# A change to a kernel

A Trainium2 kernel in Tile. Each change is traced through the code before it is run; then its result is given, and at the end why.

## The inputs

The reference program's inputs, by name, type and shape:

~~~text
x: float32 [4, 512, 256]
ctx_2048: float32 [4, 1024, 512]
mask_S_fk1: float32 [512]
mask_S_fk0: float32 [512]
L0_xattn_Wq: float32 [256, 1024]
L0_xattn_Wk: float32 [512, 1024]
L0_xattn_Wv: float32 [512, 1024]
L0_xattn_Wo: float32 [1024, 256]
L0_xattn_bo: float32 [256]
L0_xattn_token_indices_A: int32 [2]
L0_xattn_token_indices_B: int32 [2]
L1_xattn_wq: float32 [256, 256]
L1_xattn_wk: float32 [512, 64]
L1_xattn_wv: float32 [512, 64]
L1_xattn_wo: float32 [256, 256]
L1_xattn_norm_w: float32 [256]
L2_xattn_Wq: float32 [256, 1024]
L2_xattn_Wk: float32 [512, 1024]
L2_xattn_Wv: float32 [512, 1024]
L2_xattn_Wo: float32 [1024, 256]
L2_xattn_bo: float32 [256]
L2_xattn_token_indices_A: int32 [2]
L2_xattn_token_indices_B: int32 [2]
L3_xattn_Wq: float32 [256, 1024]
L3_xattn_Wk: float32 [512, 1024]
L3_xattn_Wv: float32 [512, 1024]
L3_xattn_Wo: float32 [1024, 256]
L3_xattn_bo: float32 [256]
L3_xattn_token_indices_A: int32 [2]
L3_xattn_token_indices_B: int32 [2]
~~~

## The kernel

This version passes the check below.

~~~python
from contextlib import ExitStack
import concourse.bass as bass
import concourse.tile as tile
from concourse import mybir
from concourse.masks import make_identity
from concourse._compat import with_exitstack
FP = mybir.dt.float32
BF = mybir.dt.bfloat16
I32 = mybir.dt.int32
AF = mybir.ActivationFunctionType
ALU = mybir.AluOpType
AX = mybir.AxisListType
PSUM = bass.MemoryType.PSUM
P = 128
B, S, C = 4, 512, 256
T, CT = 1024, 512
NI = S // P
NT = T // P
KC = C // P
KT = CT // P
EPS = 1e-5
SUPPRESS = 20.0
class Group:
    def __init__(self, **kw):
        self.__dict__.update(kw)
        self.masked = self.l != 1
        self.width = 64 if self.masked else 32
        self.base = 0 if self.masked else 64 * self.h
        self.rows = [slice(self.base + j * self.width, self.base + (j + 1) * self.width) for j in range(2)]
        self.name = f"{self.l}_{self.b}_{self.u}"
def units(b):
    out = []
    for l in range(4):
        for u in range(8):
            out.append(
                Group(l=l, b=b, u=u, p=u, r=u // 2, h=u % 2, first=u == 0, last=u == 7)
            )
    return out
def order():
    streams = [units(0) + units(2), units(1) + units(3)]
    at, out, ended, gq_ended = [0, 0], [], {}, -9
    def ready(s):
        if at[s] == len(streams[s]):
            return False
        g, n = streams[s][at[s]], len(out)
        if g.first and g.l > 0 and n < ended[g.l - 1, g.b] + (4 if g.l == 1 else 3):
            return False
        return not (g.first and g.l == 1 and n < gq_ended + 2)
    while any(at[s] < len(streams[s]) for s in range(2)):
        want = sorted(range(2), key=lambda s: at[s] + (8.5 if s else 0))
        s = next((s for s in want if ready(s)), None)
        if s == 1 and at[1] == 0 and at[0] < 8:
            s = None
        if s is None:
            out.append(None)
            continue
        g = streams[s][at[s]]
        if g.last:
            ended[g.l, g.b] = len(out)
            if g.l == 1:
                gq_ended = len(out)
        out.append(g)
        at[s] += 1
    return out
@with_exitstack
def kernel_body(ctx: ExitStack, tc: tile.TileContext, a: dict, out: bass.AP):
    nc = tc.nc
    def pool(name, **kw):
        return ctx.enter_context(tc.tile_pool(name=name, bufs=1, **kw))
    sb = pool("sb")
    ps = pool("ps", space=PSUM)
    def t_(shape, tag, name, bufs=1, dtype=FP):
        return sb.tile(shape, dtype, tag=tag, name=name, bufs=bufs)
    ps_all = ps.tile([P, 4, 1024], FP, tag="ps", name="ps")
    places = [0, 1, 2, 3]
    class Place:
        def __init__(self):
            self.n = places.pop(0)
            self.ap = ps_all[:, self.n, :]
        def back(self):
            places.append(self.n)
    st_all = t_([P, 2, NT + 1, 2 * S], "st", "st")
    def st_slot(n):
        return st_all[:, n // (NT + 1), n % (NT + 1), :]
    ctx.enter_context(tc.manual_schedule())
    ident = t_([P, P], "ident", "ident")
    make_identity(nc, ident)
    ones = t_([P, P], "ones", "ones")
    nc.vector.memset(ones, 1.0)
    eps = t_([P, 1], "eps", "eps")
    nc.vector.memset(eps, EPS)
    sel = t_([P, 4, 32], "sel", "sel")
    nc.vector.tensor_copy(
        sel, ident.rearrange("p (g d) -> p g d", d=32)[:, :, 16:17].to_broadcast([P, 4, 32])
    )
    def one_row(j):
        t = ident[:, j : j + 1]
        return t
    part = t_([P, 5], "part", "part")
    for n in range(3):
        nc.vector.tensor_tensor(part[:, n : n + 1], one_row(n), one_row(3 + n), ALU.add)
        nc.vector.tensor_tensor(part[:, n : n + 1], part[:, n : n + 1], one_row(64 + n), ALU.add)
        nc.vector.tensor_tensor(part[:, n : n + 1], part[:, n : n + 1], one_row(67 + n), ALU.add)
    for n in range(2):
        nc.vector.reduce_sum(part[:, 3 + n : 4 + n], ident[:, 3 * n : 3 * n + 3], axis=AX.X)
        rest = t_([P, 1], "rest", f"rest{n}")
        nc.vector.reduce_sum(rest, ident[:, 64 + 3 * n : 64 + 3 * n + 3], axis=AX.X)
        nc.vector.tensor_tensor(part[:, 3 + n : 4 + n], part[:, 3 + n : 4 + n], rest, ALU.add)
    aug_q = t_([P, S], "aug_q", "aug_q", dtype=BF)
    aug_k = {}
    def load_masks():
        def st_tile(name, shape, _n=[8]):
            _n[0] += 1
            return st_slot(_n[0])[:, 0 : shape[1]]
        m = st_tile("mask", (P, S))
        nc.vector.memset(m, 0.0)
        for j in range(2):
            for n, name in enumerate(("mask_S_fk1", "mask_S_fk0")):
                nc.sync.dma_start(
                    out=m[64 * j + 3 * n : 64 * j + 3 * n + 3, :], in_=a[name].partition_broadcast(3)
                )
        nc.vector.tensor_scalar(m, m, 1.0, SUPPRESS, ALU.subtract, ALU.mult)
        total = st_tile("mask_total", (P, S))
        nc.vector.memset(total, 0.0)
        for n in range(3):
            low = st_tile(f"mask_bf{n}", (P, S)).bitcast(BF)[:, 0:S]
            nc.vector.tensor_copy(low, m)
            wide = st_tile(f"mask_wide{n}", (P, S))
            nc.vector.tensor_copy(wide, low)
            nc.vector.scalar_tensor_tensor(
                total, wide, part[:, n : n + 1], total, ALU.mult, ALU.add
            )
            if n < 2:
                nc.vector.tensor_tensor(m, m, wide, ALU.subtract)
        nc.vector.tensor_copy(aug_q, total)
    def make_keys(l):
        idx_i = t_([P, 4], "idx_i", f"idx_i{l}", dtype=I32)
        for j, n in enumerate("AB"):
            nc.sync.dma_start(
                out=idx_i[:, 2 * j : 2 * j + 2],
                in_=a[f"L{l}_xattn_token_indices_{n}"].partition_broadcast(P),
            )
        idx = t_([P, 4], "idx", f"idx{l}")
        wrap = t_([P, 4], "wrap", f"wrap{l}")
        nc.vector.tensor_copy(idx, idx_i)
        nc.vector.tensor_scalar(wrap, idx, 0.0, float(T), ALU.is_lt, ALU.mult)
        nc.vector.tensor_tensor(idx, idx, wrap, ALU.add)
        key = st_slot(15)
        nc.gpsimd.iota(
            key, pattern=[[1, T]], base=0, channel_multiplier=0, allow_small_or_imprecise_dtypes=True
        )
        at = []
        for j in range(2):
            t = st_slot(16 + j)
            nc.vector.tensor_scalar(t, key, idx[:, 2 * j : 2 * j + 1], None, ALU.is_equal)
            nc.vector.scalar_tensor_tensor(
                t, key, idx[:, 2 * j + 1 : 2 * j + 2], t, ALU.is_equal, ALU.max
            )
            at.append(t)
        nc.vector.scalar_tensor_tensor(at[0], at[1], 0.5, at[0], ALU.is_lt, ALU.mult)
        nc.vector.tensor_scalar(at[0], at[0], part[:, 3:4], None, ALU.mult)
        aug_k[l] = t_([P, T], f"aug_k{l}", f"aug_k{l}", dtype=BF)
        nc.vector.scalar_tensor_tensor(
            aug_k[l], at[1], part[:, 4:5], at[0], ALU.mult, ALU.add
        )
    columns = {}
    def load_column(name):
        t = t_([P, KC], "col" + name, "col" + name)
        nc.sync.dma_start(out=t, in_=a[name].rearrange("(k p) -> p k", p=P))
        columns[name] = t
    xs, ctx_t = {}, {}
    def new_state(l, b):
        xs[l, b] = t_([P, KC, S], "x", f"x_{l}_{b}", bufs=5)
        return xs[l, b]
    def load_parts(b, first):
        at_slot = [-1]
        def raw_tile(name, shape):
            if not first:
                return t_(list(shape), "stage", name)
            at_slot[0] += 1
            return st_slot(at_slot[0]).rearrange("p (i c) -> p i c", i=shape[1])
        def part_x():
            raw = raw_tile(f"xraw{b}", (P, NI, C))
            nc.sync.dma_start(out=raw, in_=a["x"][b].rearrange("(i p) c -> p i c", p=P))
            def rest():
                x = new_state(0, b)
                w = Place()
                m = w.ap
                for kc in range(KC):
                    for i in range(NI):
                        nc.tensor.transpose(
                            m[:, kc * S + i * P : kc * S + (i + 1) * P],
                            raw[:, i, kc * P : (kc + 1) * P], ident,
                        )
                return lambda: (nc.scalar.copy(x, m.rearrange("p (k q) -> p k q", q=S)), w.back())
            return rest
        def part_ctx(n):
            if n == 0:
                ctx_t[b] = t_([P, KT, T], "ctx", f"ctx{b}", bufs=3)
            raw = raw_tile(f"craw_{b}_{n}", (P, 2, CT))
            nc.sync.dma_start(
                out=raw,
                in_=a["ctx_2048"][b, 2 * n * P : 2 * (n + 1) * P, :].rearrange("(t p) c -> p t c", p=P),
            )
            def rest():
                w = Place()
                m = w.ap
                for k in range(KT):
                    for i in range(2):
                        nc.tensor.transpose(
                            m[:, (2 * k + i) * P : (2 * k + i + 1) * P],
                            raw[:, i, k * P : (k + 1) * P], ident,
                        )
                def evacuate():
                    nc.scalar.copy(
                        ctx_t[b][:, :, 2 * n * P : 2 * (n + 1) * P],
                        m.rearrange("p (k q) -> p k q", q=2 * P),
                    )
                    w.back()
                return evacuate
            return rest
        return [lambda n=n: part_ctx(n) for n in range(4)] + [part_x]
    def w_tile(g, n, kk, bufs):
        return t_([P, kk, P], f"w{n}", f"w{n}_{g.name}", bufs=bufs)
    def load_k(g):
        if g.masked or g.first:
            g.wk = load_kv(g, "k")
    def load_kv(g, n):
        w = w_tile(g, n, KT, 2)
        if g.masked:
            nc.sync.dma_start(
                out=w,
                in_=a[f"L{g.l}_xattn_W{n}"][:, g.p * P : (g.p + 1) * P].rearrange("(k p) c -> p k c", p=P),
            )
        else:
            nc.gpsimd.memset(w, 0.0)
            for k in range(KT):
                nc.sync.dma_start(
                    out=w[:, k, :].rearrange("p (g d) -> p g d", d=32)[:, :, 0:16],
                    in_=a[f"L1_xattn_w{n}"][k * P : (k + 1) * P, :].rearrange("p (g d) -> p g d", d=16),
                )
        return w
    def load_qvo(g):
        if g.masked or g.first:
            g.wv = load_kv(g, "v")
        if g.masked:
            cols = slice(g.p * P, (g.p + 1) * P)
            g.wq = w_tile(g, "q", KC, 2)
            nc.sync.dma_start(
                out=g.wq, in_=a[f"L{g.l}_xattn_Wq"][:, cols].rearrange("(k p) c -> p k c", p=P)
            )
            g.wo = t_([P, C], "wo", f"wo_{g.name}", bufs=5)
            nc.sync.dma_start(out=g.wo, in_=a[f"L{g.l}_xattn_Wo"][cols, :])
        elif g.h == 0:
            g.wq = w_tile(g, "q", KC, 2)
            nc.gpsimd.memset(g.wq, 0.0)
            for k in range(KC):
                nc.sync.dma_start(
                    out=g.wq[:, k, :].rearrange("p (g d) -> p g d", d=32)[:, :, 0:16],
                    in_=a["L1_xattn_wq"][k * P : (k + 1) * P, :].rearrange(
                        "p (g r d) -> p g r d", r=4, d=16
                    )[:, :, g.r, :],
                )
        else:
            g.wo = t_([P, C], "wo", f"wo_{g.name}", bufs=5)
            nc.gpsimd.memset(g.wo, 0.0)
            for i in range(4):
                at = 64 * i + 16 * g.r
                nc.sync.dma_start(out=g.wo[32 * i : 32 * i + 16, :], in_=a["L1_xattn_wo"][at : at + 16, :])
    gq = {}
    def k_half(g, n):
        if n == 0:
            g.kt = t_([P, T], "kt" if g.masked else "kt1", f"kt_{g.name}", bufs=2 if g.masked else 1)
        w = Place()
        m = w.ap[:, 0:512]
        for k in range(KT):
            nc.tensor.matmul(
                m, lhsT=g.wk[:, k, :], rhs=ctx_t[g.b][:, k, n * 512 : (n + 1) * 512],
                start=(k == 0), stop=(k == KT - 1),
            )
        return lambda: (nc.scalar.copy(g.kt[:, n * 512 : (n + 1) * 512], m), w.back())
    def v_half(g, n):
        if n == 0:
            g.v = t_([P, NT, P], "v" if g.masked else "v1", f"v_{g.name}", bufs=2 if g.masked else 1)
        w = Place()
        m = w.ap[:, 0:512]
        for t in range(4):
            for k in range(KT):
                nc.tensor.matmul(
                    m[:, t * P : (t + 1) * P],
                    lhsT=ctx_t[g.b][:, k, (4 * n + t) * P : (4 * n + t + 1) * P], rhs=g.wv[:, k, :],
                    start=(k == 0), stop=(k == KT - 1),
                )
        def evacuate():
            nc.scalar.copy(g.v[:, 4 * n : 4 * n + 4, :], m.rearrange("p (t q) -> p t q", q=P))
            w.back()
            if not g.masked:
                v = g.v.rearrange("p t (g d) -> p t g d", d=32)
                nc.vector.memset(v[:, 4 * n : 4 * n + 4, :, 16:17], 1.0)
        return evacuate
    def project_q(g):
        g.qt = t_([P, S], "qt" if g.masked else "qt1", f"qt_{g.name}", bufs=2 if g.masked else 1)
        x = xs[g.l, g.b] if g.masked else gq[g.b, "xn"]
        w = Place()
        m = w.ap[:, 0:S]
        for k in range(KC):
            nc.tensor.matmul(m, lhsT=g.wq[:, k, :], rhs=x[:, k, :], start=(k == 0), stop=(k == KC - 1))
        return lambda: (nc.scalar.mul(g.qt, m, 0.125 if g.masked else 0.25), w.back())
    def reciprocal_rows(out_, in_, room):
        turned = room[:, 0:S]
        short = t_([P, S // 32, 1], "short", f"short{len(turns)}")
        turns.append(0)
        nc.vector.transpose(turned, in_)
        nc.vector.reciprocal(short, turned.rearrange("p (c r) -> p c r", r=32)[:, :, 0:1])
        nc.vector.transpose(
            out_.rearrange("p (c r) -> p c r", r=32), short.to_broadcast([P, S // 32, 32])
        )
    turns = []
    def norm_square(b):
        gq[b, "xn"] = t_([P, KC, S], "xn", f"xn{b}")
        nc.scalar.activation(gq[b, "xn"], xs[1, b], AF.Square)
    def rms_norm(b, room):
        x, xn, nw = xs[1, b], gq[b, "xn"], columns["L1_xattn_norm_w"]
        w = Place()
        m = w.ap[:, 0:S]
        for k in range(KC):
            nc.tensor.matmul(m, lhsT=ones, rhs=xn[:, k, :], start=(k == 0), stop=(k == KC - 1))
        def evacuate():
            inv = t_([P, S], "stage", f"inv{b}")
            nc.scalar.activation(inv, m, AF.Sqrt, bias=eps, scale=1.0 / C)
            w.back()
            reciprocal_rows(inv, inv, room)
            for k in range(KC):
                nc.vector.scalar_tensor_tensor(
                    xn[:, k, :], x[:, k, :], nw[:, k : k + 1], inv, ALU.mult, ALU.mult
                )
        return evacuate
    def scores(g):
        g.st = [st_slot((NT + 1) * g.ring + t) for t in range(NT)]
        g.mx = st_slot((NT + 1) * g.ring + NT)
        for t in range(NT):
            w = Place()
            m = w.ap
            keys = slice(t * P, (t + 1) * P)
            for j in range(2):
                nc.tensor.matmul(
                    m[:, j * S : (j + 1) * S], lhsT=g.kt[g.rows[j], keys], rhs=g.qt[g.rows[j], :],
                    start=True, stop=not g.masked,
                )
            if g.masked:
                for j in range(2):
                    nc.tensor.matmul(
                        m[:, j * S : (j + 1) * S], lhsT=aug_k[g.l][g.rows[j], keys],
                        rhs=aug_q[g.rows[j], :], start=False, stop=True,
                    )
            if not g.masked and t in (2, 5):
                nc.vector.tensor_copy(g.st[t], m)
            else:
                nc.scalar.copy(g.st[t], m)
            w.back()
            if t:
                nc.vector.tensor_tensor(g.mx, g.st[0] if t == 1 else g.mx, g.st[t], ALU.max)
    def attend(g, blocks=range(NT)):
        if blocks[0] == 0:
            g.place = Place()
            g.po, g.psum = g.place.ap[:, 0:S], g.place.ap[:, S : 2 * S]
        for t in blocks:
            for j in range(2):
                nc.tensor.matmul(
                    g.po[g.rows[j], :], lhsT=g.v[:, t, g.rows[j]], rhs=g.st[t][:, j * S : (j + 1) * S],
                    start=(t == 0), stop=(t == NT - 1),
                )
    def keep_out(g):
        half = slice(g.base, g.base + 64)
        if g.h == 0:
            gq[g.b, "o"] = t_([P, S], "o1", f"o1_{g.name}")
        nc.scalar.copy(gq[g.b, "o"][half, :], g.po[half, :])
        if g.h == 0:
            g.place.back()
    def sums(g):
        if g.masked:
            for j in range(2):
                nc.tensor.matmul(
                    g.psum[g.rows[j], :], lhsT=ones[:, 0:64], rhs=g.acc[:, j * S : (j + 1) * S],
                    start=True, stop=True,
                )
        else:
            nc.tensor.matmul(
                g.psum, lhsT=sel.rearrange("p g d -> p (g d)"), rhs=gq[g.b, "o"], start=True, stop=True
            )
    def max_rows(g):
        w = Place()
        m = w.ap
        for n in range(2 * NI):
            nc.tensor.transpose(m[:, n * P : (n + 1) * P], g.mx[:, n * P : (n + 1) * P], ident)
        g.mcol = t_([P, 2 * NI], "mcol", f"mcol_{g.name}", bufs=2)
        nc.vector.tensor_reduce(g.mcol, m.rearrange("p (n k) -> p n k", k=P), AX.X, ALU.max)
        w.back()
    def max_everywhere(g):
        g.mb_place = Place()
        g.mb = g.mb_place.ap
        for n in range(2 * NI):
            nc.tensor.transpose(
                g.mb[:, n * P : (n + 1) * P], g.mcol[:, n : n + 1].to_broadcast([P, P]), ident
            )
    def exponentials(g, t):
        st = g.st[t]
        nc.vector.tensor_tensor(st, st, g.mb, ALU.subtract)
        if t == NT - 1:
            g.mb_place.back()
        nc.scalar.activation(st, st, AF.Exp)
        if not g.masked or t == 0:
            return
        g.acc = g.mx
        if t < g.now:
            running_sum(g, t)
    def running_sum(g, t):
        nc.gpsimd.tensor_tensor(g.acc, g.st[0] if t == 1 else g.acc, g.st[t], ALU.add)
    def rest_of_sum(g, behind):
        if g.now < NT:
            gate = t_([P, 1], "gate", f"gate_{g.name}")
            nc.gpsimd.tensor_copy(gate, behind.mx[:, 0:1])
        for t in range(g.now, NT):
            running_sum(g, t)
    def normalise(g):
        if not g.masked and g.h == 0:
            return
        g.ot = t_([P, S], "ot", f"ot_{g.name}")
        reciprocal_rows(g.ot, g.psum, g.mx)
        nc.vector.tensor_tensor(g.ot, g.po if g.masked else gq[g.b, "o"], g.ot, ALU.mult)
        g.place.back()
    def project_out(g):
        if not g.masked and g.h == 0:
            return
        x, acc = xs[g.l, g.b], xs.get((g.l + 1, g.b))
        opens = acc is None
        if opens:
            acc = new_state(g.l + 1, g.b)
        w = Place()
        m = w.ap
        for k in range(KC):
            nc.tensor.matmul(
                m[:, k * S : (k + 1) * S], lhsT=g.wo[:, k * P : (k + 1) * P], rhs=g.ot,
                start=True, stop=True,
            )
        y = m.rearrange("p (k q) -> p k q", q=S)
        if opens and g.masked:
            bo = columns[f"L{g.l}_xattn_bo"]
            for k in range(KC):
                nc.vector.scalar_tensor_tensor(
                    acc[:, k, :], y[:, k, :], bo[:, k : k + 1], x[:, k, :], ALU.add, ALU.add
                )
        else:
            nc.vector.tensor_tensor(acc, y, x if opens else acc, ALU.add)
        w.back()
    def store(b):
        x = xs[4, b]
        o = t_([P, NI, C], "stage", f"out{b}")
        w = Place()
        m = w.ap
        for i in range(NI):
            for k in range(KC):
                nc.tensor.transpose(
                    m[:, i * C + k * P : i * C + (k + 1) * P], x[:, k, i * P : (i + 1) * P], ident
                )
        nc.scalar.copy(o, m.rearrange("p (i c) -> p i c", c=C))
        w.back()
        nc.sync.dma_start(out=out[b].rearrange("(i p) c -> p i c", p=P), in_=o)
    groups = order()
    place = {(g.l, g.b, g.u): n for n, g in enumerate(groups) if g is not None}
    def at(n):
        return groups[n] if 0 <= n < len(groups) else None
    def share(g):
        if not g.masked and not g.first:
            head = groups[place[1, g.b, 0]]
            g.kt, g.v = head.kt, head.v
            if g.h == 1:
                g.qt = groups[place[1, g.b, g.u - 1]].qt
    parts = {}
    for b in range(B):
        first = place[0, b, 0]
        for n, part_of in enumerate(load_parts(b, first == 0)):
            parts.setdefault(-3 if first == 0 else first - 7 + n, []).append(part_of)
    for n in range(-3, len(groups) + 3):
        g, g1, g2 = at(n), at(n - 1), at(n - 2)
        soon, next_ = at(n + 2), at(n + 1)
        rests = [p() for p in parts.get(n, ())]
        if n == -3:
            load_k(at(0))
            load_qvo(at(0))
            load_k(at(1))
            load_masks()
            make_keys(0)
        if n == 0:
            for l in (0, 2, 3):
                load_column(f"L{l}_xattn_bo")
            load_column("L1_xattn_norm_w")
        if n > -2 and at(n + 3):
            load_k(at(n + 3))
        if soon and n > -2:
            load_qvo(soon)
        kk, vv, qq, norm, last = [], [], [], [], []
        if soon and (soon.masked or soon.first):
            kk = [(3.4, lambda h=h: k_half(soon, h)) for h in range(2)]
        if next_ and (next_.masked or next_.first):
            vv = [(3.6, lambda h=h: v_half(next_, h)) for h in range(2)]
        if next_ and (next_.masked or next_.h == 0):
            qq = [(1.7, lambda: project_q(next_))]
        if next_ and not next_.masked and next_.first:
            norm = [(1.7, lambda: rms_norm(next_.b, st_slot((NT + 1) * ((n - 1) % 2) + NT)))]
        raw = [(1.0, rest) for rest in rests]
        has_y = g2 and (g2.masked or g2.h == 1)
        late_sum = g1 and g1.masked and g1.now < NT
        cover, behind, after = [], [], []
        if g1 and g1.masked:
            if late_sum and not has_y:
                cover = [(5.2, lambda: attend(g1, range(0, 6)))]
                behind = [(1.7, lambda: attend(g1, range(6, NT)))]
            else:
                cover = [(6.9, lambda: attend(g1))]
            (vv if late_sum and len(vv) == 2 else behind).insert(
                1 if late_sum and len(vv) == 2 else 0, (0.9, lambda: sums(g1))
            )
        elif g1:
            if g:
                cover = (kk or vv)[:1]
                kk, vv = (kk[1:], vv) if kk else (kk, vv[1:])
            after = [(6.9, lambda: (attend(g1), lambda: keep_out(g1))[1])]
            if g1.h == 1:
                last = [(0.4, lambda: sums(g1))]
        if has_y:
            behind.append((1.7, lambda: project_out(g2)))
        if norm:
            after = norm + after + kk + vv + raw + last + qq
        else:
            after = qq + after + kk + raw + vv + last
        def run(items):
            for _, w in items:
                done = w()
                if callable(done):
                    done()
        if g:
            g.ring = n % 2
            g.now = 5 if next_ and not next_.masked else NT
            share(g)
            scores(g)
            if g1 and g1.masked:
                rest_of_sum(g1, g)
        run(cover)
        if g:
            max_rows(g)
        run(behind)
        if g:
            max_everywhere(g)
        events = [(0.4 + 1.13 * t, lambda t=t: exponentials(g, t)) for t in range(NT)] if g else []
        now = 0.0
        for us, w in after:
            done = w()
            now += us
            if callable(done):
                while events and events[0][0] < now:
                    events.pop(0)[1]()
                done()
        for _, e in events:
            e()
        if g1:
            normalise(g1)
        if n == 0:
            make_keys(2)
            make_keys(3)
        if soon and not soon.masked and soon.first:
            norm_square(soon.b)
        if g2 and g2.l == 3 and g2.last:
            store(g2.b)
def kernel(**inputs):
    import numpy as _np
    import concourse.bacc as _bacc
    import concourse.tile as _tile
    from concourse import mybir as _mybir
    from concourse.bass_utils import run_bass_kernel_spmd as _run
    nc = _bacc.Bacc("TRN2", target_bir_lowering=False, num_devices=1)
    arrays, args = {}, {}
    for name, value in inputs.items():
        v = _np.ascontiguousarray(value)
        arrays[f"in_{name}_dram"] = v
        args[name] = nc.dram_tensor(
            f"in_{name}_dram", v.shape, _mybir.dt.from_np(v.dtype), kind="ExternalInput"
        ).ap()
    out = nc.dram_tensor("out_0_dram", (B, S, C), _mybir.dt.float32, kind="ExternalOutput").ap()
    with _tile.TileContext(nc) as tc:
        kernel_body(tc, args, out)
    r = _run(nc, [arrays], core_ids=[0])
    return r.results[0]["out_0_dram"]
~~~

## The check

Each version is built for the chip and then run in the instruction-level simulator with its race detector on. The run must end, and the outputs must be finite and agree with the reference within bounds. A version can fail by a data race, a semaphore race, a deadlock, NaN or inf, wrong values, a read of memory that it has not written, or a refusal by the build. The simulator fills memory that was never written with NaN and refuses most reads of bytes that still belong to an earlier tile. Tile gives a tile its slot at its first write; tiles of one tag take their slots in the order in which the code first writes them, while other ready work may be reordered; a deadlock over slots is found when the kernel is built. The race detector takes semaphore waits and drains, with what follows from them, as order. Queue order serves between TensorE's matmuls and transposes, except in the row-tile case below; on another engine it does not order a compute instruction's write after an earlier compute instruction's read, whatever the distance. It also counts as data races, when nothing orders them, two engines on one PSUM bank and 32-partition quadrant, reads included; two matmuls from different row tiles of one tiling mode into one bank and quadrant; and two Pool instructions in which different Q7 cores both read or both write the same 16 partitions, the cores being counted from each operand's start partition. A wait on an engine's compute instruction covers its earlier compute instructions. Most reads of SBUF or PSUM bytes last written under another tensor's name are refused, padding included.

## Change 1, to the kernel above

~~~diff
--- before.py
+++ after.py
@@ -36,32 +36,13 @@
                 Group(l=l, b=b, u=u, p=u, r=u // 2, h=u % 2, first=u == 0, last=u == 7)
             )
     return out
+TURNS = (
+    "0000000011000010101010110000000011000001010101010100101011111100"
+    "1101010101010101011011111001010101001100010100111111110011111111"
+)
 def order():
     streams = [units(0) + units(2), units(1) + units(3)]
-    at, out, ended, gq_ended = [0, 0], [], {}, -9
-    def ready(s):
-        if at[s] == len(streams[s]):
-            return False
-        g, n = streams[s][at[s]], len(out)
-        if g.first and g.l > 0 and n < ended[g.l - 1, g.b] + (4 if g.l == 1 else 3):
-            return False
-        return not (g.first and g.l == 1 and n < gq_ended + 2)
-    while any(at[s] < len(streams[s]) for s in range(2)):
-        want = sorted(range(2), key=lambda s: at[s] + (8.5 if s else 0))
-        s = next((s for s in want if ready(s)), None)
-        if s == 1 and at[1] == 0 and at[0] < 8:
-            s = None
-        if s is None:
-            out.append(None)
-            continue
-        g = streams[s][at[s]]
-        if g.last:
-            ended[g.l, g.b] = len(out)
-            if g.l == 1:
-                gq_ended = len(out)
-        out.append(g)
-        at[s] += 1
-    return out
+    return [streams[int(s)].pop(0) for s in TURNS]
 @with_exitstack
 def kernel_body(ctx: ExitStack, tc: tile.TileContext, a: dict, out: bass.AP):
     nc = tc.nc
@@ -108,6 +89,74 @@
         nc.vector.tensor_tensor(part[:, 3 + n : 4 + n], part[:, 3 + n : 4 + n], rest, ALU.add)
     aug_q = t_([P, S], "aug_q", "aug_q", dtype=BF)
     aug_k = {}
+    MASKED = (0, 2, 3)
+    NX = 4 * len(MASKED)
+    FAR = 4.0 * T
+    rank = t_([P, NX], "rank", "rank")
+    key_rows = {}
+    def order_keys():
+        tok_i = t_([P, NX], "tok_i", "tok_i", dtype=I32)
+        for i, l in enumerate(MASKED):
+            for j, n in enumerate("AB"):
+                at = 4 * i + 2 * j
+                nc.sync.dma_start(
+                    out=tok_i[:, at : at + 2],
+                    in_=a[f"L{l}_xattn_token_indices_{n}"].partition_broadcast(P),
+                )
+        def room(n, k=NX):
+            return st_slot(17)[:, n * 256 : n * 256 + k]
+        def square(n):
+            return room(n, NX * NX).rearrange("p (j i) -> p j i", i=NX)
+        def of_j(t):
+            return t.rearrange("p (j o) -> p j o", o=1).to_broadcast([P, NX, NX])
+        def of_i(t):
+            return t.rearrange("p (o i) -> p o i", o=1).to_broadcast([P, NX, NX])
+        tok, valid, first, far = (t_([P, NX], n, n) for n in ("tok", "valid", "first", "far"))
+        pos, key = t_([P, NT], "pos", "pos"), t_([P, NT], "key", "key")
+        col, some = t_([P, 1], "col", "col"), t_([P, 4], "some", "some")
+        before = square(0)
+        nc.gpsimd.iota(
+            before, pattern=[[1, NX], [-1, NX]], base=0, channel_multiplier=0,
+            allow_small_or_imprecise_dtypes=True,
+        )
+        nc.gpsimd.iota(
+            pos, pattern=[[P, NT]], base=0, channel_multiplier=1, allow_small_or_imprecise_dtypes=True
+        )
+        nc.vector.tensor_copy(tok, tok_i)
+        nc.vector.tensor_scalar(far, tok, 0.0, float(T), ALU.is_lt, ALU.mult)
+        nc.vector.tensor_tensor(tok, tok, far, ALU.add)
+        nc.vector.tensor_scalar(valid, tok, 0.0, None, ALU.is_ge)
+        nc.vector.scalar_tensor_tensor(valid, tok, float(T), valid, ALU.is_lt, ALU.mult)
+        same = square(1)
+        nc.vector.tensor_tensor(same, of_j(tok), of_i(tok), ALU.is_equal)
+        nc.vector.scalar_tensor_tensor(same, before, 0.5, same, ALU.is_gt, ALU.mult)
+        nc.vector.tensor_reduce(first, same, AX.X, ALU.max)
+        nc.vector.scalar_tensor_tensor(first, first, 0.5, valid, ALU.is_lt, ALU.mult)
+        nc.vector.tensor_tensor(same, of_j(tok), of_i(tok), ALU.is_gt)
+        nc.vector.tensor_tensor(same, same, of_i(first), ALU.mult)
+        nc.vector.reduce_sum(rank, same, axis=AX.X)
+        nc.vector.reduce_sum(some[:, 0:1], first, axis=AX.X)
+        nc.vector.tensor_tensor(far, tok, rank, ALU.subtract)
+        nc.vector.scalar_tensor_tensor(far, far, -FAR, first, ALU.add, ALU.mult)
+        nc.vector.tensor_scalar(far, far, FAR, None, ALU.add)
+        nc.vector.tensor_copy(col, pos[:, 0:1])
+        nc.vector.tensor_scalar(pos, pos, some[:, 0:1], None, ALU.subtract)
+        nc.vector.tensor_copy(key, pos)
+        for j in range(NX):
+            nc.vector.scalar_tensor_tensor(key, pos, far[:, j : j + 1], key, ALU.is_ge, ALU.add)
+        nc.vector.tensor_scalar(far, rank, col, None, ALU.is_equal)
+        nc.vector.tensor_tensor(far, far, first, ALU.mult)
+        nc.vector.tensor_tensor(far, far, tok, ALU.mult)
+        nc.vector.reduce_sum(some[:, 1:2], far, axis=AX.X)
+        nc.vector.tensor_scalar(some[:, 2:3], pos[:, 0:1], 0.0, None, ALU.is_ge)
+        nc.vector.scalar_tensor_tensor(
+            key[:, 0:1], key[:, 0:1], some[:, 2:3], some[:, 1:2], ALU.mult, ALU.add
+        )
+        for b in range(B):
+            key_rows[b] = t_([P, NT], f"key_rows{b}", f"key_rows{b}", dtype=I32)
+            nc.vector.tensor_scalar(key_rows[b], key, float(T * b), None, ALU.add)
+        nc.vector.scalar_tensor_tensor(rank, rank, 1.0, valid, ALU.add, ALU.mult)
+        nc.vector.tensor_scalar(rank, rank, 1.0, None, ALU.subtract)
     def load_masks():
         def st_tile(name, shape, _n=[8]):
             _n[0] += 1
@@ -133,36 +182,25 @@
             if n < 2:
                 nc.vector.tensor_tensor(m, m, wide, ALU.subtract)
         nc.vector.tensor_copy(aug_q, total)
-    def make_keys(l):
-        idx_i = t_([P, 4], "idx_i", f"idx_i{l}", dtype=I32)
-        for j, n in enumerate("AB"):
-            nc.sync.dma_start(
-                out=idx_i[:, 2 * j : 2 * j + 2],
-                in_=a[f"L{l}_xattn_token_indices_{n}"].partition_broadcast(P),
-            )
-        idx = t_([P, 4], "idx", f"idx{l}")
-        wrap = t_([P, 4], "wrap", f"wrap{l}")
-        nc.vector.tensor_copy(idx, idx_i)
-        nc.vector.tensor_scalar(wrap, idx, 0.0, float(T), ALU.is_lt, ALU.mult)
-        nc.vector.tensor_tensor(idx, idx, wrap, ALU.add)
-        key = st_slot(15)
+    def make_keys():
+        key = st_slot(15)[:, 0:P]
         nc.gpsimd.iota(
-            key, pattern=[[1, T]], base=0, channel_multiplier=0, allow_small_or_imprecise_dtypes=True
+            key, pattern=[[1, P]], base=0, channel_multiplier=0, allow_small_or_imprecise_dtypes=True
         )
-        at = []
-        for j in range(2):
-            t = st_slot(16 + j)
-            nc.vector.tensor_scalar(t, key, idx[:, 2 * j : 2 * j + 1], None, ALU.is_equal)
+        for i, l in enumerate(MASKED):
+            at = []
+            for j in range(2):
+                t = st_slot(15 + i // 2)[:, (1 + 2 * (i % 2) + j) * P : (2 + 2 * (i % 2) + j) * P]
+                one, two = (rank[:, 4 * i + 2 * j + n : 4 * i + 2 * j + n + 1] for n in range(2))
+                nc.vector.tensor_scalar(t, key, one, None, ALU.is_equal)
+                nc.vector.scalar_tensor_tensor(t, key, two, t, ALU.is_equal, ALU.max)
+                at.append(t)
+            nc.vector.scalar_tensor_tensor(at[0], at[1], 0.5, at[0], ALU.is_lt, ALU.mult)
+            nc.vector.tensor_scalar(at[0], at[0], part[:, 3:4], None, ALU.mult)
+            aug_k[l] = t_([P, P], f"aug_k{l}", f"aug_k{l}", dtype=BF)
             nc.vector.scalar_tensor_tensor(
-                t, key, idx[:, 2 * j + 1 : 2 * j + 2], t, ALU.is_equal, ALU.max
-            )
-            at.append(t)
-        nc.vector.scalar_tensor_tensor(at[0], at[1], 0.5, at[0], ALU.is_lt, ALU.mult)
-        nc.vector.tensor_scalar(at[0], at[0], part[:, 3:4], None, ALU.mult)
-        aug_k[l] = t_([P, T], f"aug_k{l}", f"aug_k{l}", dtype=BF)
-        nc.vector.scalar_tensor_tensor(
-            aug_k[l], at[1], part[:, 4:5], at[0], ALU.mult, ALU.add
-        )
+                aug_k[l], at[1], part[:, 4:5], at[0], ALU.mult, ALU.add
+            )
     columns = {}
     def load_column(name):
         t = t_([P, KC], "col" + name, "col" + name)
@@ -198,10 +236,14 @@
             if n == 0:
                 ctx_t[b] = t_([P, KT, T], "ctx", f"ctx{b}", bufs=3)
             raw = raw_tile(f"craw_{b}_{n}", (P, 2, CT))
-            nc.sync.dma_start(
-                out=raw,
-                in_=a["ctx_2048"][b, 2 * n * P : 2 * (n + 1) * P, :].rearrange("(t p) c -> p t c", p=P),
-            )
+            for i in range(2):
+                nc.gpsimd.indirect_dma_start(
+                    out=raw[:, i, :], out_offset=None,
+                    in_=a["ctx_2048"].rearrange("b t c -> (b t) c"),
+                    in_offset=bass.IndirectOffsetOnAxis(
+                        ap=key_rows[b][:, 2 * n + i : 2 * n + i + 1], axis=0
+                    ),
+                )
             def rest():
                 w = Place()
                 m = w.ap
@@ -345,15 +387,15 @@
             for j in range(2):
                 nc.tensor.matmul(
                     m[:, j * S : (j + 1) * S], lhsT=g.kt[g.rows[j], keys], rhs=g.qt[g.rows[j], :],
-                    start=True, stop=not g.masked,
-                )
-            if g.masked:
+                    start=True, stop=not g.masked or t > 0,
+                )
+            if g.masked and t == 0:
                 for j in range(2):
                     nc.tensor.matmul(
                         m[:, j * S : (j + 1) * S], lhsT=aug_k[g.l][g.rows[j], keys],
                         rhs=aug_q[g.rows[j], :], start=False, stop=True,
                     )
-            if not g.masked and t in (2, 5):
+            if t in ((3,) if g.masked else (2, 5)):
                 nc.vector.tensor_copy(g.st[t], m)
             else:
                 nc.scalar.copy(g.st[t], m)
@@ -484,13 +526,19 @@
     for n in range(-3, len(groups) + 3):
         g, g1, g2 = at(n), at(n - 1), at(n - 2)
         soon, next_ = at(n + 2), at(n + 1)
-        rests = [p() for p in parts.get(n, ())]
+        rests = []
+        def start_parts():
+            rests.extend(p() for p in parts.get(n, ()))
+        if n > -3:
+            start_parts()
         if n == -3:
+            order_keys()
+            start_parts()
             load_k(at(0))
             load_qvo(at(0))
             load_k(at(1))
             load_masks()
-            make_keys(0)
+            make_keys()
         if n == 0:
             for l in (0, 2, 3):
                 load_column(f"L{l}_xattn_bo")
@@ -531,7 +579,7 @@
         if has_y:
             behind.append((1.7, lambda: project_out(g2)))
         if norm:
-            after = norm + after + kk + vv + raw + last + qq
+            after = after + kk + vv[:-1] + norm + raw + vv[-1:] + last + qq
         else:
             after = qq + after + kk + raw + vv + last
         def run(items):
@@ -550,6 +598,8 @@
         if g:
             max_rows(g)
         run(behind)
+        if norm:
+            norm_square(next_.b)
         if g:
             max_everywhere(g)
         events = [(0.4 + 1.13 * t, lambda t=t: exponentials(g, t)) for t in range(NT)] if g else []
@@ -565,11 +615,6 @@
             e()
         if g1:
             normalise(g1)
-        if n == 0:
-            make_keys(2)
-            make_keys(3)
-        if soon and not soon.masked and soon.first:
-            norm_square(soon.b)
         if g2 and g2.l == 3 and g2.last:
             store(g2.b)
 def kernel(**inputs):
~~~

### Trace

1. The hunks in order.
- `order()` becomes a fixed 128-character `TURNS` list popping two streams.
- `order_keys` is new. It adds `rank`, `tok_i`, `tok`, `valid`, `first`, `far`, `pos`, `key`, `col`, `some` and `key_rows0..3`, with scratch in slot 17 of `st_all`.
- `make_keys` now serves all three masked layers from `rank`, in slots 15 and 16; `aug_k` shrinks to [P, 128].
- `part_ctx` gathers ctx rows with two indirect DMAs on gpsimd.
- `scores` runs the mask matmuls only for t == 0; masked t == 3 is evacuated by VectorE.
- At n = -3 the parts start after `order_keys`.
- `norm` moves behind the first V half, `norm_square` moves to iteration first-1, and the calls at n == 0 go.

2. Does `TURNS` empty both streams? Ones per eight characters are 0,3,5,0,3,4,3,6 (24) and 5,4,6,4,3,4,6,8 (40). That is 64 ones and 64 zeros, and each stream holds 2 × 32 groups. No pop hits an empty list and no group is left.

3. Is each layer's input finished before use? `project_out(g2)` for the last group runs in `behind` at last+2. `project_q(next_)` runs in `after` at first-1, so first >= last+3 is needed.
- b0: L0 0-7, L1 10-21, L2 24-31, L3 34-44.
- b1: L0 8-23, L1 32-49, L2 52-61, L3 64-77.
- b2: L0 46-63, L1 66-80, L2 83-99, L3 102-119.
- b3: L0 79-88, L1 91-107, L2 110-117, L3 120-127.

Every gap is at least 3. `norm_square(next_.b)` follows `run(behind)` at first-1, for example n = 9, where `project_out` of group 7 has just completed `xs[1, 0]`. The former gap of 4 is no longer needed.

4. Do single-buffer L1 tiles collide? The L1 spans 10-21, 32-49, 66-80 and 91-107 are disjoint. For 32, `kt1` is written at n = 30, while the last b0 scores ran at 21. Consecutive L1 groups 10-13: at n = 11 `project_q` of u2 writes `qt1` after `scores` of u1 has read it. `keep_out` of u2 at 13 allocates `o1` after `normalise` of u1 at 12. These close.

5. Can tag `stage` deadlock? With norm and raw in one iteration, `inv` would be first written before the raw tile's transposes. Norm iterations are 9, 31, 65, 90. Parts run at first-7+n: 1-5, 39-43, 72-76. Stores run at 46, 79, 121, 129. None coincide, and each raw tile is consumed in its own iteration. Closed.

6. Does tag `x` (5 slots) suffice? At n = 43 the live ones are b0 states 3 and 4, b1 state 2 (state 1 was last read at 35), and the new b2 state 0. `x_0_2` takes the slot of `x_2_0`, free since 30. `x_1_2` at 48 takes that of `x_1_1`, last read at 35. At 76 `x_0_3` takes that of `x_0_2`, last projected at 62. Tag `ctx` with 3 slots holds b0-b2 at 39; b3 at 72 takes b0's, unused since L3. `wo`, `wk`, `wv`, `kt` and `v` go by distance in n, which the new order leaves alone.

7. Is the norm room still in use? `st_slot((NT + 1) * ((n - 1) % 2) + NT)` is `g1.mx`, read by `sums(g1)`. At 9, 31, 65, 90 both g and g1 are masked, so `g1.now` is NT. `late_sum` is false and `sums` sits in `behind`, before. `vv` has exactly two entries, so `vv[:-1]` and `vv[-1:]` are one half each, and neither `norm` nor a V half holds more than one Place beside `g1.place` and `mb_place`. Four suffice.

8. Index arithmetic. `before` is j - i, so after the reduce `first` is 1 for a valid token without an earlier equal. `rank_j` counts distinct valid smaller tokens. `some[:, 0:1]` is the count K <= 12. `pos` becomes 128c + p - K. Adding `pos >= tok_j - rank_j` for first tokens yields the m-th unselected token; others have `far` = 4096 and never count. Example with tokens {0, 5}: `far` = 0 and 4, so pos 0 gives 1, pos 3 gives 4, pos 4 gives 6. For p < K in column 0, `key` times `some[:, 2:3]` is 0 and `some[:, 1:2]` supplies the token of rank p. Position 1023 gives at most 1023. The result is a permutation of 0..1023, exact in fp32. `key_rows` adds 1024b and writes int32, in range of a (b t) view if each batch has T rows. The earlier negative-index wrap by T and the four 256-row loads agree with that.

9. Does permuting keys change results? K and V both come from the same `ctx_t[b]`, and every layer sums over all keys, so softmax attention keeps its value. Selected tokens occupy rows 0..K-1 of block 0. In `make_keys`, invalid ranks become -1 and duplicates share a rank, so both match as before. Old `aug_k` was zero on unselected keys, so dropping the pair for t > 0 drops only zeros. `stop=not g.masked or t > 0` leaves only t = 0 open, and there `keys` is 0:128, which fits [P, 128].

10. Setup scratch. `before` is slot 17 columns 0:144, `same` 256:400. Raw loads use slots 0-4, masks 9-16. `make_keys` then writes slot 15 columns 0:640 and slot 16 columns 128:384, after the mask readers in program order; all are one tile, so Tile orders them. `rank` is finalised at the end of `order_keys`, before `make_keys`. Space falls: `aug_k` loses 5376 bytes while the new small tiles add well under 1 KiB.

11. New operands. The indirect copy is issued from gpsimd, where the Trainium skill's DMA page puts indirect DMA. Its destination `raw[:, i, :]` is 128 partitions of 512 floats, its offset a [P, 1] int32 column written earlier under its own name, its source at offset zero. A later gather waits on `stage`, whose readers were written in the previous iteration, so no cycle forms. Iota runs on Pool from partition 0 into SBUF. Broadcast reads on VectorE start in quadrant 0 for both inputs. `col` is a [P, 1] fp32 tile passed whole as scalar, as `eps` is to an activation; the acceptance is likely but not printed for this instruction.

12. Banks in `scores`. The t = 3 copy by VectorE reads fp32 from PSUM with no second input; `w.back()` only reorders Python places and Tile orders the next writer. Heads j = 0 and j = 1 come from row tiles 0 and 64 but write separate banks (512 floats each). The PSUM page's rule on row tiles sharing a bank is not touched.

13. Weighing. No fault was found. The riskiest new access is the gather through `key_rows`; the lines that close it are `nc.vector.scalar_tensor_tensor(key, pos, far[:, j : j + 1], key, ALU.is_ge, ALU.add)` and the later `scalar_tensor_tensor` on `key[:, 0:1]`, which together keep the indices a permutation inside each batch. What remains is builder acceptance of the new operand forms. The forecast is a pass.

Verdict before the run: it passes the check (chance of passing: 85 in 100).

### Result

The version passed the check. It also gave the right result on a Trainium2 chip.

## Why change 1 passed

A near version deadlocked:

~~~text
DeadlockException: Deadlock detected!
Tile wq_1_1_2_3921 (needed by I-3922, InstMemset from kernel.py::298) is waiting for a slot of tag 'wq' of pool 'sb' (bufs=2); all of that tag's slots are held by wq_1_1_0_3554, wq_2_0_0_3815.
Tile kt_1_1_0_3633 (needed by I-3644, InstTensorCopy from kernel.py::323) is waiting for a slot of tag 'kt1' of pool 'sb' (bufs=1); all of that tag's slots are held by kt_1_0_0_1781.
If the tiles on a line above must be live at the same time, raise bufs= for their tag or give some of them another tag.
  line 635, in kernel: with _tile.TileContext(nc) as tc:
~~~

From that version to this one:

~~~diff
--- before.py
+++ after.py
@@ -38,5 +38,5 @@
     return out
 TURNS = (
-    "0000000011010101010101001101010101010100110000000000000011111100"
+    "0000000011000010101010110000000011000001010101010100101011111100"
     "1101010101010101011011111001010101001100010100111111110011111111"
 )
~~~

The easiest break is the handover of tag `kt1` (bufs=1) between two batches in layer 1. `k_half(soon, h)` first writes the next head's `kt1` two places before that head, while every layer-1 group reads `head.kt` in `scores`. So a head at place n needs the previous batch's last layer-1 group at n-2 or earlier. The old `order()` said this with `n < gq_ended + 2`; now only the `TURNS` string does.

In the printed string, layer 1 runs at 10-21, 32-49, 66-80 and 91-107. The next heads write `kt1` at 30, 64 and 89, after the last scores at 21, 49 and 80.

The near string puts batch 0's layer 1 at 10, 12, 14, 16, 18, 20, 22, 23 and batch 1's head at 24. Its K copy is issued at n = 22, but `scores` at n = 23 still reads the old tile. The message says exactly this: `kt_1_1_0_3633` waits for the one slot held by `kt_1_0_0_1781`. The `wq_1_1_2_3921` line is likely a consequence: its slots are held by `wq_1_1_0` and `wq_2_0_0`, whose `project_q` calls come at 23 and 25, behind the stuck copy. The deciding rule comes from the code and the message.

The trace in hindsight. Step 4 decided it, with "`kt1` is written at n = 30, while the last b0 scores ran at 21". Its word "disjoint" is true but not sufficient: the near version's batch 0 and batch 1 spans do not overlap at 23 and 24 either. It worked out one handover only; 64 against 49 and 89 against 80 hold too.

Step 12 is false in "row tiles 0 and 64": that holds for masked groups, but layer 1 has `self.width` 32, so its rows start at 0 and 32, or 64 and 96. The two heads still write separate banks.

The recounted spans and the 5376 bytes agree. Step 6 passed over the weight tags without counting, and step 11 guessed at `col` as a scalar; the pass settles both.

To carry over. When a computed schedule is replaced by a fixed list, check each guard of the old scheduler against the list. For a one-slot tag, compare the place where the next tile is first written, prefetch distance included, with the old tile's last read; spans that do not overlap are not enough.
